# A change to a kernel

A Trainium2 kernel in Tile for eight cores. Each change is traced through the code before it is run; then its result is given, and at the end why.

## The inputs

From the reference program:

~~~python
kernel_name = 'mk_adaln_ffn_d2_seqx_r4_bd82c9'
~~~

The reference program's inputs, by name, type and shape, before any split over the cores:

~~~text
x: bfloat16 [64, 64, 1024]
cond_128: bfloat16 [64, 128]
fside_S_0: bfloat16 [64]
L0_cond_weight: bfloat16 [64, 16, 9]
L0_cond_c_weight: bfloat16 [64, 128]
L0_ffn_W_base: bfloat16 [1024, 1024]
L0_ffn_b_base: bfloat16 [1024]
L0_ffn_W_router: bfloat16 [8, 1024]
L0_ffn_lora_A: bfloat16 [8, 16, 1024]
L0_ffn_lora_B: bfloat16 [8, 1024, 16]
L1_cond_W0: bfloat16 [128, 128]
L1_cond_b0: bfloat16 [128]
L1_cond_W1: bfloat16 [128, 128]
L1_cond_b1: bfloat16 [128]
L1_cond_W2: bfloat16 [128, 8]
L1_cond_b2: bfloat16 [8]
L1_cond_weight: bfloat16 [8, 64, 64, 1]
L1_cond_bias_k: bfloat16 [8, 64]
L1_ffn_W_base: bfloat16 [1024, 1024]
L1_ffn_b_base: bfloat16 [1024]
L1_ffn_W_gate: bfloat16 [8, 1024]
L1_ffn_W_thr: bfloat16 [1024]
L1_ffn_b_thr: bfloat16 [1]
L1_ffn_A_w: bfloat16 [8, 16, 1024]
L1_ffn_B_w: bfloat16 [8, 1024, 16]
~~~

## The kernel

This version passes the check below.

~~~python
from concourse import mybir
import concourse.bass as bass
from contextlib import ExitStack
from concourse.libnrt import PhysicalAddress, get_dma_mask_from_physical, logical_to_physical_core_id
BF = mybir.dt.bfloat16
F32 = mybir.dt.float32
ALU = mybir.AluOpType
ACTF = mybir.ActivationFunctionType
AX = mybir.AxisListType
ALL = ("core_a", "core_b", "hbm")
P = 128
NS = 8
C = 64
L = 1024
KB = 8
XW = 1032
PA = 652
PB = 640
GO = 140
BIG = 3.0e38
CHUNKS = [(q, h * 512, 512) for q in range(3) for h in range(2)] + [(3, 0, 512), (3, 512, 256), (3, 768, 256)]
def input_shard_spec():
    return {
        "x": (ALL, None, None),
        "cond_128": (ALL, None),
        "L0_ffn_W_base": (None, ALL),
        "L0_ffn_W_router": (None, ALL),
        "L0_ffn_lora_A": (None, None, ALL),
        "L0_ffn_lora_B": (None, ALL, None),
        "L1_ffn_W_base": (None, ALL),
        "L1_ffn_W_gate": (None, ALL),
        "L1_ffn_W_thr": (ALL,),
        "L1_ffn_A_w": (None, None, ALL),
        "L1_ffn_B_w": (None, ALL, None),
    }
def kernel(tc, ins, outs):
    nc = tc.nc
    out = outs[0]
    groups = [list(range(8))]
    x = ins["x"]
    with (
        tc.sbuf_pool(name="const", bufs=1) as cp,
        tc.sbuf_pool(name="small", bufs=4) as sp,
        tc.psum_pool(name="pc", bufs=2) as pc,
        tc.psum_pool(name="pm", bufs=4) as pm,
        tc.psum_pool(name="ph", bufs=1) as ph,
        tc.psum_pool(name="pt", bufs=1) as pt,
        ExitStack() as stack,
    ):
        wta = [cp.tile([P, KB, PA], BF, name=f"wta{i}") for i in range(2)]
        wtb = [cp.tile([P, KB, PB], BF, name=f"wtb{i}") for i in range(2)]
        land = [cp.tile([P, 8, n], BF, name=f"land{i}") for i, (_, _, n) in enumerate(CHUNKS)]
        nch = len(CHUNKS)
        cc = stack.enter_context(tc.collective(
            replica_groups=groups, shared_outs=[*(t[:] for t in wta + wtb + land)], sems=nch + 4,
        ))
        order = stack.enter_context(tc.manual_schedule())
        gmask = cp.tile([C, 4], BF, name="gmask")
        nc.gpsimd.memset(gmask[:], 1.0)
        nc.gpsimd.affine_select(
            out=gmask[:], in_=gmask[:], compare_op=ALU.is_ge, fill=0.0, base=0,
            pattern=[[-16, 4]], channel_multiplier=1,
        )
        nc.gpsimd.affine_select(
            out=gmask[:], in_=gmask[:], compare_op=ALU.is_ge, fill=0.0, base=15,
            pattern=[[16, 4]], channel_multiplier=-1,
        )
        ident = cp.tile([P, P], BF, name="ident")
        nc.gpsimd.memset(ident[:], 1.0)
        nc.gpsimd.affine_select(
            out=ident[:], in_=ident[:], compare_op=ALU.is_equal, fill=0.0, base=0,
            pattern=[[-1, P]], channel_multiplier=1,
        )
        xt = [cp.tile([P, n, XW], BF, name=f"xx{i}") for i, n in enumerate((2, 2, 4))]
        xs = [(xt[0], 0), (xt[0], 1), (xt[1], 0), (xt[1], 1), (xt[2], 0), (xt[2], 1), (xt[2], 2), (xt[2], 3)]
        for t in xt:
            nc.vector.memset(t[:, :, 0:4], 0.0)
            nc.vector.memset(t[:, :, 1026:XW], 0.0)
        def load_x(eng, i, up):
            s = (slice(0, 2), slice(2, 4), slice(4, 8))[i]
            lo, o = (C, 3) if up else (0, 4)
            eng.dma_start(out=xt[i][lo:lo + C, :, o:o + L], in_=x[s].rearrange("n c l -> c n l"))
        cwn = cp.tile([C, 16, 9], BF, name="cwn")
        wn = [cp.tile([P, 8, P], BF, name=f"wn{i}") for i in range(2)]
        an = [cp.tile([P, P], BF, name=f"an{i}") for i in range(2)]
        bn = [cp.tile([P, 8, 16], BF, name=f"bn{i}") for i in range(2)]
        rn = [cp.tile([8 + i, P], BF, name=f"rn{i}") for i in range(2)]
        condn = cp.tile([NS, P], BF, name="condn")
        ccwn = cp.tile([C, P], BF, name="ccwn")
        fsb = cp.tile([P, C], BF, name="fsb")
        wc0 = cp.tile([P, P], BF, name="wc0")
        wc1 = cp.tile([P, P], BF, name="wc1")
        wc2 = cp.tile([P, 8], BF, name="wc2")
        bc0 = cp.tile([P, 1], BF, name="bc0")
        bc1 = cp.tile([P, 1], BF, name="bc1")
        b2b = cp.tile([P, 8], BF, name="b2b")
        wk = cp.tile([P, 4, C], BF, name="wk")
        bk = cp.tile([8, C], BF, name="bk")
        bth = cp.tile([P, 1], BF, name="bth")
        bb = [cp.tile([P, L], BF, name=f"bb{i}") for i in range(2)]
        nc.sync.dma_start(out=cwn[:], in_=ins["L0_cond_weight"][:, :, :])
        load_x(nc.scalar, 0, True)
        load_x(nc.sync, 0, False)
        nc.scalar.dma_start(out=wn[0][:], in_=ins["L0_ffn_W_base"].rearrange("(p b) d -> p b d", b=8))
        nc.sync.dma_start(out=an[0][:], in_=ins["L0_ffn_lora_A"].rearrange("e r d -> (e r) d"))
        nc.scalar.dma_start(out=rn[0][:], in_=ins["L0_ffn_W_router"][:, :])
        load_x(nc.sync, 1, False)
        load_x(nc.scalar, 1, True)
        load_x(nc.sync, 2, False)
        load_x(nc.scalar, 2, True)
        nc.gpsimd.dma_start(out=condn[:], in_=ins["cond_128"][:, :])
        nc.gpsimd.dma_start(out=ccwn[:], in_=ins["L0_cond_c_weight"][:, :])
        nc.gpsimd.dma_start(out=fsb[:], in_=ins["fside_S_0"][:].partition_broadcast(P))
        nc.gpsimd.dma_start(out=bn[0][:], in_=ins["L0_ffn_lora_B"].rearrange("e o r -> o e r"))
        nc.sync.dma_start(out=wc0[:], in_=ins["L1_cond_W0"][:, :])
        nc.sync.dma_start(out=bc0[:], in_=ins["L1_cond_b0"][:].rearrange("(p a) -> p a", a=1))
        nc.sync.dma_start(out=wc1[:], in_=ins["L1_cond_W1"][:, :])
        nc.sync.dma_start(out=bc1[:], in_=ins["L1_cond_b1"][:].rearrange("(p a) -> p a", a=1))
        nc.sync.dma_start(out=wc2[:], in_=ins["L1_cond_W2"][:, :])
        nc.sync.dma_start(out=b2b[:], in_=ins["L1_cond_b2"][:].partition_broadcast(P))
        pay = [cp.tile([P, PA + PB], BF, name=f"pay{i}") for i in range(2)]
        for i in range(2):
            nc.vector.memset(pay[i][:, P + 8 + i:GO], 0.0)
        def shard_transpose(i):
            tw = pm.tile([P, 8, P], BF, name="mm")
            for b in range(8):
                nc.tensor.transpose(tw[:, b, :], wn[i][:, b, :], ident[:])
            nr = 8 + i
            ta = pt.tile([P, P + 16], BF, name="t")
            nc.tensor.transpose(ta[:, 0:P], an[i][:], ident[:])
            nc.tensor.transpose(ta[:, P:P + nr], rn[i][:], ident[0:nr, 0:nr])
            d0 = pay[i][:, GO:PA].rearrange("d (p b) -> d b p", b=8)
            nc.scalar.copy(d0, tw[:, :, 0:64])
            nc.vector.tensor_copy(pay[i][:, 0:P + nr], ta[:, 0:P + nr])
            d1 = pay[i][:, PA:PA + 512].rearrange("d (p b) -> d b p", b=8)
            nc.vector.tensor_copy(d1, tw[:, :, 64:128])
        def shard_b(i):
            tb = pt.tile([P, P], BF, name="t")
            nc.tensor.transpose(tb[:], bn[i][:].rearrange("o e r -> o (e r)"), ident[:])
            nc.vector.tensor_copy(pay[i][:, PA + 512:PA + PB], tb[:])
        def gather(i, part):
            dst = (wta, wtb)[part][i]
            src = pay[i][:, 0:PA] if part == 0 else pay[i][:, PA:PA + PB]
            sem = cc.sems[nch + 2 * i + part]
            inc = cc.remote_dma_broadcast_einops(dst[:], src, remote_sem=sem, repeat="R p f -> S p R f")
            cc.wait_inc(sem, inc, acquire=[dst[:]])
        wrep = cp.tile([C, 10, 4, 16], BF, name="wrep")
        nc.vector.memset(wrep[:, 9], 0.0)
        nc.vector.tensor_tensor(
            wrep[:, 0:9], cwn[:].rearrange("c i k -> c k i").unsqueeze(2).to_broadcast([C, 9, 4, 16]),
            gmask[:].unsqueeze(1).unsqueeze(3).to_broadcast([C, 9, 4, 16]), op=ALU.mult,
        )
        tcw = pt.tile([P, 5, C], BF, name="t")
        for m in range(5):
            nc.tensor.transpose(
                tcw[:, m, :], wrep[:, 2 * m:2 * m + 2].rearrange("c k g i -> c (k g i)"), ident[0:C, 0:C]
            )
        cw = cp.tile([P, 5, C], BF, name="cw")
        nc.vector.tensor_copy(cw[:], tcw[:])
        y0 = [cp.tile([P, KB, P], BF, name=f"y0_{q}") for q in range(4)]
        sbc = cp.tile([P, NS * C], F32, name="sbc")
        def conv(q, hb):
            pcv = pm.tile([P, 4, P], F32, name="mm")
            for b in range(4):
                kb = hb * 4 + b
                for s in range(2):
                    t, j = xs[2 * q + s]
                    for m in range(5):
                        o = kb * P + 2 * m
                        nc.tensor.matmul(
                            pcv[:, b, s * C:(s + 1) * C], lhsT=t[:, j, o:o + P], rhs=cw[:, m, :],
                            start=(m == 0), stop=(m == 4),
                        )
            return pcv
        def conv_out(q, hb, pcv):
            nc.vector.tensor_tensor(
                y0[q][:, hb * 4:hb * 4 + 4, :], pcv[:],
                sbc[:, q * P:(q + 1) * P].unsqueeze(1).to_broadcast([P, 4, P]), op=ALU.add,
            )
        c00 = conv(0, 0)
        tct = pt.tile([P, 80], BF, name="t")
        nc.tensor.transpose(tct[:, 0:8], condn[:], ident[0:8, 0:8])
        nc.tensor.transpose(tct[:, 8:72], ccwn[:], ident[0:C, 0:C])
        ct = cp.tile([P, 72], BF, name="ct")
        nc.vector.tensor_copy(ct[:], tct[:, 0:72])
        condT, ccwT = ct[:, 0:8], ct[:, 8:72]
        shard_transpose(0)
        c01 = conv(0, 1)
        ps = ph.tile([P, NS, C], F32, name="h")
        for n in range(NS):
            nc.tensor.matmul(ps[:, n, :], lhsT=ct[:, n:n + 1].to_broadcast([P, P]), rhs=ccwT, start=True, stop=True)
        nc.vector.tensor_tensor(
            sbc[:].rearrange("p (n c) -> p n c", c=C), ps[:], fsb[:].unsqueeze(1).to_broadcast([P, NS, C]), op=ALU.add
        )
        conv_out(0, 0, c00)
        conv_out(0, 1, c01)
        gather(0, 0)
        c10 = conv(1, 0)
        shard_b(0)
        gather(0, 1)
        nc.gpsimd.dma_start(out=bb[0][:], in_=ins["L0_ffn_b_base"][:].partition_broadcast(P))
        nc.gpsimd.dma_start(out=wn[1][:], in_=ins["L1_ffn_W_base"].rearrange("(p b) d -> p b d", b=8))
        nc.gpsimd.dma_start(out=an[1][:], in_=ins["L1_ffn_A_w"].rearrange("e r d -> (e r) d"))
        nc.gpsimd.dma_start(out=rn[1][0:8, :], in_=ins["L1_ffn_W_gate"][:, :])
        nc.gpsimd.dma_start(out=rn[1][8:9, :], in_=ins["L1_ffn_W_thr"][:].rearrange("(a c) -> a c", a=1))
        nc.gpsimd.dma_start(out=bn[1][:], in_=ins["L1_ffn_B_w"].rearrange("e o r -> o e r"))
        nc.gpsimd.dma_start(out=bb[1][:], in_=ins["L1_ffn_b_base"][:].partition_broadcast(P))
        nc.sync.dma_start(
            out=wk[:], in_=ins["L1_cond_weight"].rearrange("(a k) o i z -> (k o) a (i z)", k=2)
        )
        nc.sync.dma_start(out=bk[:], in_=ins["L1_cond_bias_k"][:, :])
        nc.sync.dma_start(out=bth[:], in_=ins["L1_ffn_b_thr"][:].partition_broadcast(P))
        conv_out(1, 0, c10)
        c11 = conv(1, 1)
        conv_out(1, 1, c11)
        p1 = ph.tile([P, 8], F32, name="h")
        nc.tensor.matmul(p1[:], lhsT=wc0[:], rhs=condT, start=True, stop=True)
        h1 = cp.tile([P, 8], BF, name="h1")
        nc.scalar.activation(h1[:], p1[:], ACTF.Gelu, bias=bc0[:])
        c20 = conv(2, 0)
        conv_out(2, 0, c20)
        p2 = ph.tile([P, 8], F32, name="h")
        nc.tensor.matmul(p2[:], lhsT=wc1[:], rhs=h1[:], start=True, stop=True)
        h2 = cp.tile([P, 8], BF, name="h2")
        nc.scalar.activation(h2[:], p2[:], ACTF.Gelu, bias=bc1[:])
        c21 = conv(2, 1)
        conv_out(2, 1, c21)
        p3 = ph.tile([P, 8, 8], F32, name="h")
        for n in range(NS):
            nc.tensor.matmul(p3[:, n, :], lhsT=h2[:, n:n + 1].to_broadcast([P, P]), rhs=wc2[:], start=True, stop=True)
        lg = cp.tile([P, 8, 8], F32, name="lg")
        nc.vector.tensor_tensor(lg[:], p3[:], b2b[:].unsqueeze(1).to_broadcast([P, 8, 8]), op=ALU.add)
        lmx = cp.tile([P, 8], F32, name="lmx")
        nc.vector.reduce_max(lmx[:], lg[:], axis=AX.X)
        nc.vector.tensor_tensor(lg[:], lg[:], lmx[:].unsqueeze(2).to_broadcast([P, 8, 8]), op=ALU.subtract)
        nc.scalar.activation(lg[:], lg[:], ACTF.Exp)
        c30 = conv(3, 0)
        conv_out(3, 0, c30)
        lsm = cp.tile([P, 8], F32, name="lsm")
        nc.vector.reduce_sum(lsm[:], lg[:], axis=AX.X)
        nc.vector.reciprocal(lsm[:], lsm[:])
        att = cp.tile([P, 8, 8], F32, name="att")
        nc.vector.tensor_tensor(att[:], lg[:], lsm[:].unsqueeze(2).to_broadcast([P, 8, 8]), op=ALU.mult)
        attb = cp.tile([P, 64], BF, name="attb")
        nc.vector.tensor_copy(attb[:], att[:].rearrange("p n k -> p (n k)"))
        attP = cp.tile([P, 4, 8], F32, name="attP")
        av = att[:].rearrange("p (q s) k -> p q s k", s=2)
        nc.vector.tensor_copy(attP[0:C], av[0:C, :, 0, :])
        nc.vector.tensor_copy(attP[C:P], av[C:P, :, 1, :])
        nbth = cp.tile([P, 1], F32, name="nbth")
        nc.vector.tensor_scalar(nbth[:], bth[:], -1.0, None, op0=ALU.mult)
        c31 = conv(3, 1)
        conv_out(3, 1, c31)
        xb = cp.tile([P, 4, L], BF, name="xb")
        def residual(eng, q):
            for s, o in ((0, 4), (1, 3)):
                t, j = xs[2 * q + s]
                r = slice(s * C, (s + 1) * C)
                eng.tensor_tensor(xb[r, q, :], t[r, j, o:o + L], bb[0][r, :], op=ALU.add)
        aggb = cp.tile([P, NS * C], F32, name="aggb")
        attT = cp.tile([8, NS, P], BF, name="attT")
        def aggb_1():
            tat = pt.tile([8, NS, P], BF, name="t")
            for n in range(NS):
                nc.tensor.transpose(tat[:, n, :], attb[:, 8 * n:8 * n + 8], ident[:])
            nc.scalar.copy(attT[:], tat[:])
        def aggb_2():
            pab = pc.tile([P, NS * C], F32, name="cv")
            for n in range(NS):
                nc.tensor.matmul(pab[:, n * C:(n + 1) * C], lhsT=attT[:, n, :], rhs=bk[:], start=True, stop=True)
            nc.scalar.copy(aggb[:], pab[:])
        wkd = cp.tile([P, 4, 2, C], BF, name="wkd")
        wkT = cp.tile([P, 8, C], BF, name="wkT")
        prod = cp.tile([P, 4, C, 8], F32, name="prod")
        aggw = cp.tile([P, 4, C], F32, name="aggw")
        aggd = cp.tile([P, 4, 2, C], BF, name="aggd")
        def aggw_1():
            nc.vector.tensor_copy(wkd[:], wk[:].unsqueeze(2).to_broadcast([P, 4, 2, C]))
            twk = pt.tile([P, 4, 2, C], BF, name="t")
            for a in range(4):
                nc.tensor.transpose(
                    twk[:, a].rearrange("p k o -> p (k o)"), wkd[:, a].rearrange("p d i -> p (d i)"), ident[:]
                )
            nc.scalar.copy(wkT[:], twk[:].rearrange("p a k o -> p (a k) o"))
        def aggw_2():
            for q in range(4):
                nc.gpsimd.tensor_tensor(
                    prod[:, q], wkT[:].rearrange("p k o -> p o k"),
                    attP[:, q].unsqueeze(1).to_broadcast([P, C, 8]), op=ALU.mult,
                )
        def aggw_3():
            nc.vector.memset(aggd[:], 0.0)
            nc.vector.reduce_sum(aggw[:], prod[:], axis=AX.X)
            nc.vector.tensor_copy(aggd[0:C, :, 0, :], aggw[0:C])
            nc.vector.tensor_copy(aggd[C:P, :, 1, :], aggw[C:P])
        def lora_gate(layer, yt):
            nr = 8 + layer
            hp = ph.tile([P, P + 16], F32, name="h")
            for kb in range(KB):
                nc.tensor.matmul(
                    hp[:, 0:P + nr], lhsT=yt[:, kb, :], rhs=wta[layer][:, kb, 0:P + nr],
                    start=(kb == 0), stop=(kb == KB - 1),
                )
            lt = sp.tile([P, 16], F32, name="lt")
            nc.vector.tensor_copy(lt[:, 0:nr], hp[:, P:P + nr])
            nmx = sp.tile([P, 1], F32, name="nmx")
            ex = sp.tile([P, 8], F32, name="ex")
            w = sp.tile([P, 8], F32, name="w")
            ws = sp.tile([P, 1], F32, name="ws")
            if layer == 0:
                m8 = sp.tile([P, 8], F32, name="m8")
                nc.vector.max(m8[:], lt[:, 0:8])
                nc.vector.tensor_scalar(nmx[:], m8[:, 0:1], -1.0, None, op0=ALU.mult)
                nc.scalar.activation(ex[:], lt[:, 0:8], ACTF.Exp, bias=nmx[:])
                nc.vector.memset(m8[:, 2:8], BIG)
                mr = sp.tile([P, 8], F32, name="mr")
                nc.vector.match_replace(mr[:], m8[:], lt[:, 0:8], BIG)
                nc.vector.scalar_tensor_tensor(
                    w[:], mr[:], BIG, ex[:], op0=ALU.is_ge, op1=ALU.mult, accum_out=ws[:]
                )
            else:
                es = sp.tile([P, 1], F32, name="es")
                ez = sp.tile([P, 1], F32, name="ez")
                nc.vector.reduce_max(nmx[:], lt[:, 0:8], axis=AX.X, negate=True)
                nc.scalar.activation(ez[:], lt[:, 8:9], ACTF.Exp, bias=nbth[:], scale=-1.0)
                nc.scalar.activation(ex[:], lt[:, 0:8], ACTF.Exp, bias=nmx[:], accum_out=es[:])
                nc.vector.tensor_scalar(ez[:], ez[:], 1.0, None, op0=ALU.add)
                nc.vector.reciprocal(ez[:], ez[:])
                nc.vector.tensor_scalar(ez[:], ez[:], es[:], 0.125, op0=ALU.mult, op1=ALU.mult)
                nc.vector.tensor_scalar(w[:], ex[:], ez[:], 0.0, op0=ALU.subtract, op1=ALU.max)
                nc.vector.reduce_sum(ws[:], w[:], axis=AX.X)
                nc.vector.scalar_tensor_tensor(ws[:], ws[:], 0.0, ws[:], op0=ALU.is_equal, op1=ALU.add)
            rs = sp.tile([P, 1], F32, name="rs")
            nc.vector.reciprocal(rs[:], ws[:])
            nc.vector.tensor_scalar(w[:], w[:], rs[:], 2.0, op0=ALU.mult, op1=ALU.mult)
            hw = sp.tile([P, 8, 16], BF, name="hw")
            nc.vector.tensor_tensor(
                hw[:], hp[:, 0:P].rearrange("p (e r) -> p e r", r=16),
                w[:].unsqueeze(2).to_broadcast([P, 8, 16]), op=ALU.mult,
            )
            return hw
        def ffn(layer, yt, pieces, extra=()):
            hw = lora_gate(layer, yt)
            extra = list(extra)
            accs = []
            hT = None
            def base(acc, c0, n, kb):
                w = wta[layer][:, kb, GO + c0:GO + c0 + n] if c0 < 512 else wtb[layer][:, kb, c0 - 512:c0 - 512 + n]
                nc.tensor.matmul(acc[:, 0:n], lhsT=yt[:, kb, :], rhs=w, start=(kb == 0), stop=False)
            def finish(acc, c0, n, evict):
                nc.tensor.matmul(
                    acc[:, 0:n], lhsT=hT[:], rhs=wtb[layer][:, c0 // P:(c0 + n) // P, 512:PB], start=False, stop=True
                )
                evict(acc[:, 0:n], c0, n)
            for i, (c0, n, evict) in enumerate(pieces):
                acc = pm.tile([P, 512], F32, name="mm")
                for kb in range(KB):
                    base(acc, c0, n, kb)
                    if i == 1 and kb == 2:
                        ht = pt.tile([P, P], BF, name="t")
                        nc.tensor.transpose(ht[:], hw[:].rearrange("p e r -> p (e r)"), ident[:])
                        hT = sp.tile([P, P], BF, name="hT")
                        nc.scalar.copy(hT[:], ht[:])
                    if i == 1 and kb == 5:
                        finish(*accs[0])
                if i == 0:
                    accs.append((acc, c0, n, evict))
                else:
                    finish(acc, c0, n, evict)
                if extra:
                    extra.pop(0)()
            for e in extra:
                e()
        x1 = [cp.tile([P, L], BF, name=f"x1_{q}") for q in range(4)]
        x1b = [cp.tile([P, L], BF, name=f"x1b_{q}") for q in range(4)]
        def layer0(q, extra=()):
            def evict(acc, c0, n):
                nc.vector.tensor_tensor(x1[q][:, c0:c0 + n], acc, xb[:, q, c0:c0 + n], op=ALU.add)
            ffn(0, y0[q], [(0, 512, evict), (512, 512, evict)], extra)
            nc.gpsimd.tensor_tensor(x1b[q][:], x1[q][:], bb[1][:], op=ALU.add)
        def mix(q):
            for hb in range(2):
                pcv = pc.tile([P, 4, P], F32, name="cv")
                for b in range(4):
                    kb = hb * 4 + b
                    nc.tensor.matmul(
                        pcv[:, b, :], lhsT=x1[q][:, kb * P:(kb + 1) * P],
                        rhs=aggd[:, q].rearrange("p d o -> p (d o)"), start=True, stop=True,
                    )
                nc.vector.tensor_tensor(
                    y0[q][:, hb * 4:hb * 4 + 4, :], pcv[:],
                    aggb[:, q * P:(q + 1) * P].unsqueeze(1).to_broadcast([P, 4, P]), op=ALU.add,
                )
        def layer1(q):
            pieces = []
            for i, (cq, c0, n) in enumerate(CHUNKS):
                if cq == q:
                    def evict(acc, c0, n, i=i):
                        nc.vector.tensor_tensor(land[i][:, 0, :], acc, x1b[q][:, c0:c0 + n], op=ALU.add)
                    pieces.append((c0, n, evict))
            ffn(1, y0[q], pieces)
        residual(nc.vector, 0)
        layer0(0, [lambda: (aggb_1(), residual(nc.vector, 1)), lambda: (aggw_1(), aggw_2())])
        shard_transpose(1)
        layer0(1, [lambda: (aggb_2(), shard_b(1)), lambda: aggw_3()])
        gather(1, 0)
        gather(1, 1)
        residual(nc.gpsimd, 2)
        mix(0)
        layer0(2)
        residual(nc.vector, 3)
        mix(1)
        layer1(0)
        layer0(3)
        mix(2)
        layer1(1)
        mix(3)
        layer1(2)
        layer1(3)
        outv = out.rearrange("(R q s) c l -> q (s c) R l", q=4, s=2)
        def phys(rank, arm):
            chip = arm.logical - arm.logical % 8
            return logical_to_physical_core_id(chip + rank, arm.node_id_4, trn_type="TRN2")
        for arm in tc.SwitchCoreId([mybir.EngineType.Pool, mybir.EngineType.SP], n=256):
            me = arm.logical % 8
            root = phys(0, arm)
            if me == 0:
                cc.wait_entry_barrier(synchronizes=[land[0][:]])
                total = sum(get_dma_mask_from_physical(phys(r, arm), root).bit_count() for r in range(1, 8))
                for i, (q, c0, n) in enumerate(CHUNKS):
                    cc.wait_inc(cc.sems[i], total, acquire=[land[i][:]])
                    nc.sync.dma_start(out=outv[q, :, :, c0:c0 + n], in_=land[i][:])
            else:
                to = PhysicalAddress.from_phys(root, node_id=arm.node_id_4)
                mask = get_dma_mask_from_physical(phys(me, arm), root)
                for i in range(nch):
                    cc.remote_dma(
                        land[i][:, me, :], land[i][:, 0, :], remote_sem=cc.sems[i],
                        pid=to.pnc, routing_id=to.rid, dma_engine_mask=mask,
                    )
~~~

## The check

Each version is built for the chip and then run in the instruction-level simulator with its race detector on. The run must end, and the outputs must be finite and agree with the reference within bounds. A version can fail by a data race, a semaphore race, a deadlock, NaN or inf, wrong values, a read of memory that it has not written, or a refusal by the build. The simulator fills memory that was never written with NaN and refuses most reads of bytes that still belong to an earlier tile. Tile gives a tile its slot at its first write; tiles of one tag take their slots in the order in which the code first writes them, while other ready work may be reordered; a deadlock over slots is found when the kernel is built.

## Change 1, to the kernel above

~~~diff
--- before.py
+++ after.py
@@ -41,9 +41,8 @@
     with (
         tc.sbuf_pool(name="const", bufs=1) as cp,
         tc.sbuf_pool(name="small", bufs=4) as sp,
-        tc.psum_pool(name="pc", bufs=2) as pc,
-        tc.psum_pool(name="pm", bufs=4) as pm,
-        tc.psum_pool(name="ph", bufs=1) as ph,
+        tc.psum_pool(name="pm", bufs=5) as pm,
+        tc.psum_pool(name="ph", bufs=2) as ph,
         tc.psum_pool(name="pt", bufs=1) as pt,
         ExitStack() as stack,
     ):
@@ -55,6 +54,15 @@
             replica_groups=groups, shared_outs=[*(t[:] for t in wta + wtb + land)], sems=nch + 4,
         ))
         order = stack.enter_context(tc.manual_schedule())
+        zero = cp.tile([P, 512], BF, name="zero")
+        nc.vector.memset(zero[:], 0.0)
+        junk = cp.tile([P, 1], F32, name="junk")
+        nc.scalar.activation(junk[:], zero[:, 0:1], ACTF.Gelu)
+        def warm(n):
+            pw = ph.tile([P, 512], F32, name="h")
+            for _ in range(n):
+                nc.tensor.matmul(pw[:], lhsT=zero[:, 0:P], rhs=zero[:], start=True, stop=True)
+        warm(6)
         gmask = cp.tile([C, 4], BF, name="gmask")
         nc.gpsimd.memset(gmask[:], 1.0)
         nc.gpsimd.affine_select(
@@ -71,6 +79,17 @@
             out=ident[:], in_=ident[:], compare_op=ALU.is_equal, fill=0.0, base=0,
             pattern=[[-1, P]], channel_multiplier=1,
         )
+        kmask = cp.tile([C, 8], BF, name="kmask")
+        def build_kmask():
+            nc.gpsimd.memset(kmask[:], 1.0)
+            nc.gpsimd.affine_select(
+                out=kmask[:], in_=kmask[:], compare_op=ALU.is_ge, fill=0.0, base=0,
+                pattern=[[-8, 8]], channel_multiplier=1,
+            )
+            nc.gpsimd.affine_select(
+                out=kmask[:], in_=kmask[:], compare_op=ALU.is_ge, fill=0.0, base=7,
+                pattern=[[8, 8]], channel_multiplier=-1,
+            )
         xt = [cp.tile([P, n, XW], BF, name=f"xx{i}") for i, n in enumerate((2, 2, 4))]
         xs = [(xt[0], 0), (xt[0], 1), (xt[1], 0), (xt[1], 1), (xt[2], 0), (xt[2], 1), (xt[2], 2), (xt[2], 3)]
         for t in xt:
@@ -95,7 +114,7 @@
         bc1 = cp.tile([P, 1], BF, name="bc1")
         b2b = cp.tile([P, 8], BF, name="b2b")
         wk = cp.tile([P, 4, C], BF, name="wk")
-        bk = cp.tile([8, C], BF, name="bk")
+        bkn = cp.tile([C, C], BF, name="bkn")
         bth = cp.tile([P, 1], BF, name="bth")
         bb = [cp.tile([P, L], BF, name=f"bb{i}") for i in range(2)]
         nc.sync.dma_start(out=cwn[:], in_=ins["L0_cond_weight"][:, :, :])
@@ -112,12 +131,21 @@
         nc.gpsimd.dma_start(out=ccwn[:], in_=ins["L0_cond_c_weight"][:, :])
         nc.gpsimd.dma_start(out=fsb[:], in_=ins["fside_S_0"][:].partition_broadcast(P))
         nc.gpsimd.dma_start(out=bn[0][:], in_=ins["L0_ffn_lora_B"].rearrange("e o r -> o e r"))
+        build_kmask()
         nc.sync.dma_start(out=wc0[:], in_=ins["L1_cond_W0"][:, :])
+        nc.sync.dma_start(
+            out=wk[:], in_=ins["L1_cond_weight"].rearrange("(a k) o i z -> (k o) a (i z)", k=2)
+        )
         nc.sync.dma_start(out=bc0[:], in_=ins["L1_cond_b0"][:].rearrange("(p a) -> p a", a=1))
         nc.sync.dma_start(out=wc1[:], in_=ins["L1_cond_W1"][:, :])
         nc.sync.dma_start(out=bc1[:], in_=ins["L1_cond_b1"][:].rearrange("(p a) -> p a", a=1))
         nc.sync.dma_start(out=wc2[:], in_=ins["L1_cond_W2"][:, :])
         nc.sync.dma_start(out=b2b[:], in_=ins["L1_cond_b2"][:].partition_broadcast(P))
+        nc.sync.dma_start(
+            out=bkn[:].rearrange("(n k) o -> n k o", k=8),
+            in_=ins["L1_cond_bias_k"][:, :].unsqueeze(0).to_broadcast([8, 8, C]),
+        )
+        nc.sync.dma_start(out=bth[:], in_=ins["L1_ffn_b_thr"][:].partition_broadcast(P))
         pay = [cp.tile([P, PA + PB], BF, name=f"pay{i}") for i in range(2)]
         for i in range(2):
             nc.vector.memset(pay[i][:, P + 8 + i:GO], 0.0)
@@ -177,14 +205,16 @@
                 y0[q][:, hb * 4:hb * 4 + 4, :], pcv[:],
                 sbc[:, q * P:(q + 1) * P].unsqueeze(1).to_broadcast([P, 4, P]), op=ALU.add,
             )
+        warm(2)
         c00 = conv(0, 0)
+        shard_transpose(0)
         tct = pt.tile([P, 80], BF, name="t")
         nc.tensor.transpose(tct[:, 0:8], condn[:], ident[0:8, 0:8])
         nc.tensor.transpose(tct[:, 8:72], ccwn[:], ident[0:C, 0:C])
         ct = cp.tile([P, 72], BF, name="ct")
         nc.vector.tensor_copy(ct[:], tct[:, 0:72])
         condT, ccwT = ct[:, 0:8], ct[:, 8:72]
-        shard_transpose(0)
+        gather(0, 0)
         c01 = conv(0, 1)
         ps = ph.tile([P, NS, C], F32, name="h")
         for n in range(NS):
@@ -192,24 +222,18 @@
         nc.vector.tensor_tensor(
             sbc[:].rearrange("p (n c) -> p n c", c=C), ps[:], fsb[:].unsqueeze(1).to_broadcast([P, NS, C]), op=ALU.add
         )
+        shard_b(0)
         conv_out(0, 0, c00)
         conv_out(0, 1, c01)
-        gather(0, 0)
-        c10 = conv(1, 0)
-        shard_b(0)
-        gather(0, 1)
-        nc.gpsimd.dma_start(out=bb[0][:], in_=ins["L0_ffn_b_base"][:].partition_broadcast(P))
         nc.gpsimd.dma_start(out=wn[1][:], in_=ins["L1_ffn_W_base"].rearrange("(p b) d -> p b d", b=8))
         nc.gpsimd.dma_start(out=an[1][:], in_=ins["L1_ffn_A_w"].rearrange("e r d -> (e r) d"))
         nc.gpsimd.dma_start(out=rn[1][0:8, :], in_=ins["L1_ffn_W_gate"][:, :])
         nc.gpsimd.dma_start(out=rn[1][8:9, :], in_=ins["L1_ffn_W_thr"][:].rearrange("(a c) -> a c", a=1))
+        gather(0, 1)
+        nc.gpsimd.dma_start(out=bb[0][:], in_=ins["L0_ffn_b_base"][:].partition_broadcast(P))
         nc.gpsimd.dma_start(out=bn[1][:], in_=ins["L1_ffn_B_w"].rearrange("e o r -> o e r"))
         nc.gpsimd.dma_start(out=bb[1][:], in_=ins["L1_ffn_b_base"][:].partition_broadcast(P))
-        nc.sync.dma_start(
-            out=wk[:], in_=ins["L1_cond_weight"].rearrange("(a k) o i z -> (k o) a (i z)", k=2)
-        )
-        nc.sync.dma_start(out=bk[:], in_=ins["L1_cond_bias_k"][:, :])
-        nc.sync.dma_start(out=bth[:], in_=ins["L1_ffn_b_thr"][:].partition_broadcast(P))
+        c10 = conv(1, 0)
         conv_out(1, 0, c10)
         c11 = conv(1, 1)
         conv_out(1, 1, c11)
@@ -234,6 +258,9 @@
         nc.vector.reduce_max(lmx[:], lg[:], axis=AX.X)
         nc.vector.tensor_tensor(lg[:], lg[:], lmx[:].unsqueeze(2).to_broadcast([P, 8, 8]), op=ALU.subtract)
         nc.scalar.activation(lg[:], lg[:], ACTF.Exp)
+        wkd = cp.tile([P, 4, 2, C], BF, name="wkd")
+        wkT = cp.tile([P, 8, C], BF, name="wkT")
+        nc.vector.tensor_copy(wkd[:], wk[:].unsqueeze(2).to_broadcast([P, 4, 2, C]))
         c30 = conv(3, 0)
         conv_out(3, 0, c30)
         lsm = cp.tile([P, 8], F32, name="lsm")
@@ -241,14 +268,21 @@
         nc.vector.reciprocal(lsm[:], lsm[:])
         att = cp.tile([P, 8, 8], F32, name="att")
         nc.vector.tensor_tensor(att[:], lg[:], lsm[:].unsqueeze(2).to_broadcast([P, 8, 8]), op=ALU.mult)
-        attb = cp.tile([P, 64], BF, name="attb")
-        nc.vector.tensor_copy(attb[:], att[:].rearrange("p n k -> p (n k)"))
+        attb = cp.tile([P, P], BF, name="attb")
+        nc.vector.memset(attb[:, C:P], 0.0)
+        nc.vector.tensor_copy(attb[:, 0:C], att[:].rearrange("p n k -> p (n k)"))
         attP = cp.tile([P, 4, 8], F32, name="attP")
         av = att[:].rearrange("p (q s) k -> p q s k", s=2)
         nc.vector.tensor_copy(attP[0:C], av[0:C, :, 0, :])
         nc.vector.tensor_copy(attP[C:P], av[C:P, :, 1, :])
         nbth = cp.tile([P, 1], F32, name="nbth")
         nc.vector.tensor_scalar(nbth[:], bth[:], -1.0, None, op0=ALU.mult)
+        twk = pt.tile([P, 4, 2, C], BF, name="t")
+        for a in range(4):
+            nc.tensor.transpose(
+                twk[:, a].rearrange("p k o -> p (k o)"), wkd[:, a].rearrange("p d i -> p (d i)"), ident[:]
+            )
+        nc.scalar.copy(wkT[:], twk[:].rearrange("p a k o -> p (a k) o"))
         c31 = conv(3, 1)
         conv_out(3, 1, c31)
         xb = cp.tile([P, 4, L], BF, name="xb")
@@ -258,41 +292,28 @@
                 r = slice(s * C, (s + 1) * C)
                 eng.tensor_tensor(xb[r, q, :], t[r, j, o:o + L], bb[0][r, :], op=ALU.add)
         aggb = cp.tile([P, NS * C], F32, name="aggb")
-        attT = cp.tile([8, NS, P], BF, name="attT")
+        attT = cp.tile([P, P], BF, name="attT")
+        bkd = cp.tile([P, NS, C], BF, name="bkd")
         def aggb_1():
-            tat = pt.tile([8, NS, P], BF, name="t")
-            for n in range(NS):
-                nc.tensor.transpose(tat[:, n, :], attb[:, 8 * n:8 * n + 8], ident[:])
+            tat = pt.tile([P, P], BF, name="t")
+            nc.tensor.transpose(tat[:], attb[:], ident[:])
             nc.scalar.copy(attT[:], tat[:])
         def aggb_2():
-            pab = pc.tile([P, NS * C], F32, name="cv")
-            for n in range(NS):
-                nc.tensor.matmul(pab[:, n * C:(n + 1) * C], lhsT=attT[:, n, :], rhs=bk[:], start=True, stop=True)
+            pab = pm.tile([P, NS * C], F32, name="mm")
+            nc.tensor.matmul(pab[:], lhsT=attT[:], rhs=bkd[:].rearrange("p n o -> p (n o)"), start=True, stop=True)
             nc.scalar.copy(aggb[:], pab[:])
-        wkd = cp.tile([P, 4, 2, C], BF, name="wkd")
-        wkT = cp.tile([P, 8, C], BF, name="wkT")
         prod = cp.tile([P, 4, C, 8], F32, name="prod")
         aggw = cp.tile([P, 4, C], F32, name="aggw")
         aggd = cp.tile([P, 4, 2, C], BF, name="aggd")
-        def aggw_1():
-            nc.vector.tensor_copy(wkd[:], wk[:].unsqueeze(2).to_broadcast([P, 4, 2, C]))
-            twk = pt.tile([P, 4, 2, C], BF, name="t")
-            for a in range(4):
-                nc.tensor.transpose(
-                    twk[:, a].rearrange("p k o -> p (k o)"), wkd[:, a].rearrange("p d i -> p (d i)"), ident[:]
-                )
-            nc.scalar.copy(wkT[:], twk[:].rearrange("p a k o -> p (a k) o"))
-        def aggw_2():
-            for q in range(4):
-                nc.gpsimd.tensor_tensor(
-                    prod[:, q], wkT[:].rearrange("p k o -> p o k"),
-                    attP[:, q].unsqueeze(1).to_broadcast([P, C, 8]), op=ALU.mult,
-                )
-        def aggw_3():
-            nc.vector.memset(aggd[:], 0.0)
-            nc.vector.reduce_sum(aggw[:], prod[:], axis=AX.X)
-            nc.vector.tensor_copy(aggd[0:C, :, 0, :], aggw[0:C])
-            nc.vector.tensor_copy(aggd[C:P, :, 1, :], aggw[C:P])
+        def agg_prod(eng, q):
+            eng.tensor_tensor(
+                prod[:, q], wkT[:].rearrange("p k o -> p o k"),
+                attP[:, q].unsqueeze(1).to_broadcast([P, C, 8]), op=ALU.mult,
+            )
+        def agg_sum(q):
+            nc.vector.reduce_sum(aggw[:, q], prod[:, q], axis=AX.X)
+            nc.vector.tensor_copy(aggd[0:C, q, 0, :], aggw[0:C, q])
+            nc.vector.tensor_copy(aggd[C:P, q, 1, :], aggw[C:P, q])
         def lora_gate(layer, yt):
             nr = 8 + layer
             hp = ph.tile([P, P + 16], F32, name="h")
@@ -339,48 +360,48 @@
                 w[:].unsqueeze(2).to_broadcast([P, 8, 16]), op=ALU.mult,
             )
             return hw
-        def ffn(layer, yt, pieces, extra=()):
-            hw = lora_gate(layer, yt)
-            extra = list(extra)
-            accs = []
-            hT = None
-            def base(acc, c0, n, kb):
-                w = wta[layer][:, kb, GO + c0:GO + c0 + n] if c0 < 512 else wtb[layer][:, kb, c0 - 512:c0 - 512 + n]
-                nc.tensor.matmul(acc[:, 0:n], lhsT=yt[:, kb, :], rhs=w, start=(kb == 0), stop=False)
-            def finish(acc, c0, n, evict):
-                nc.tensor.matmul(
-                    acc[:, 0:n], lhsT=hT[:], rhs=wtb[layer][:, c0 // P:(c0 + n) // P, 512:PB], start=False, stop=True
-                )
-                evict(acc[:, 0:n], c0, n)
-            for i, (c0, n, evict) in enumerate(pieces):
-                acc = pm.tile([P, 512], F32, name="mm")
-                for kb in range(KB):
-                    base(acc, c0, n, kb)
-                    if i == 1 and kb == 2:
-                        ht = pt.tile([P, P], BF, name="t")
-                        nc.tensor.transpose(ht[:], hw[:].rearrange("p e r -> p (e r)"), ident[:])
-                        hT = sp.tile([P, P], BF, name="hT")
-                        nc.scalar.copy(hT[:], ht[:])
-                    if i == 1 and kb == 5:
-                        finish(*accs[0])
-                if i == 0:
-                    accs.append((acc, c0, n, evict))
-                else:
-                    finish(acc, c0, n, evict)
-                if extra:
-                    extra.pop(0)()
-            for e in extra:
-                e()
+        class Ffn:
+            def __init__(self, layer, yt, pieces):
+                self.layer, self.yt, self.pieces = layer, yt, pieces
+                self.accs = {}
+            def gate(self):
+                self.hw = lora_gate(self.layer, self.yt)
+            def base(self, i, lo=0, hi=KB):
+                c0, n, _ = self.pieces[i]
+                if lo == 0:
+                    self.accs[i] = pm.tile([P, 512], F32, name="mm")
+                wa, wb = wta[self.layer], wtb[self.layer]
+                for kb in range(lo, hi):
+                    w = wa[:, kb, GO + c0:GO + c0 + n] if c0 < 512 else wb[:, kb, c0 - 512:c0 - 512 + n]
+                    nc.tensor.matmul(self.accs[i][:, 0:n], lhsT=self.yt[:, kb, :], rhs=w, start=(kb == 0), stop=False)
+            def turn(self):
+                ht = pt.tile([P, P], BF, name="t")
+                nc.tensor.transpose(ht[:], self.hw[:].rearrange("p e r -> p (e r)"), ident[:])
+                self.hT = sp.tile([P, P], BF, name="hT")
+                nc.scalar.copy(self.hT[:], ht[:])
+            def finish(self, i):
+                c0, n, evict = self.pieces[i]
+                acc = self.accs[i][:, 0:n]
+                b = wtb[self.layer][:, c0 // P:(c0 + n) // P, 512:PB]
+                nc.tensor.matmul(acc, lhsT=self.hT[:], rhs=b, start=False, stop=True)
+                evict(acc, c0, n)
+            def tail(self):
+                self.base(1, 0, 4)
+                self.turn()
+                self.base(1, 4, 8)
+                self.finish(0)
+                self.finish(1)
         x1 = [cp.tile([P, L], BF, name=f"x1_{q}") for q in range(4)]
         x1b = [cp.tile([P, L], BF, name=f"x1b_{q}") for q in range(4)]
-        def layer0(q, extra=()):
+        def layer0(q):
             def evict(acc, c0, n):
                 nc.vector.tensor_tensor(x1[q][:, c0:c0 + n], acc, xb[:, q, c0:c0 + n], op=ALU.add)
-            ffn(0, y0[q], [(0, 512, evict), (512, 512, evict)], extra)
-            nc.gpsimd.tensor_tensor(x1b[q][:], x1[q][:], bb[1][:], op=ALU.add)
+            return Ffn(0, y0[q], [(0, 512, evict), (512, 512, evict)])
+        def add_b1(eng, q):
+            eng.tensor_tensor(x1b[q][:], x1[q][:], bb[1][:], op=ALU.add)
         def mix(q):
             for hb in range(2):
-                pcv = pc.tile([P, 4, P], F32, name="cv")
+                pcv = pm.tile([P, 4, P], F32, name="mm")
                 for b in range(4):
                     kb = hb * 4 + b
                     nc.tensor.matmul(
@@ -398,25 +419,82 @@
                     def evict(acc, c0, n, i=i):
                         nc.vector.tensor_tensor(land[i][:, 0, :], acc, x1b[q][:, c0:c0 + n], op=ALU.add)
                     pieces.append((c0, n, evict))
-            ffn(1, y0[q], pieces)
+            return Ffn(1, y0[q], pieces)
+        f0 = [layer0(q) for q in range(4)]
+        f1 = [layer1(q) for q in range(4)]
+        nc.gpsimd.memset(bkd[:], 0.0)
+        nc.vector.memset(aggd[:], 0.0)
+        nc.gpsimd.tensor_tensor(
+            bkd[0:C], bkn[:].unsqueeze(1).to_broadcast([C, NS, C]),
+            kmask[:].unsqueeze(2).to_broadcast([C, NS, C]), op=ALU.mult,
+        )
+        f0[0].gate()
+        aggb_1()
+        agg_prod(nc.vector, 0)
+        agg_sum(0)
         residual(nc.vector, 0)
-        layer0(0, [lambda: (aggb_1(), residual(nc.vector, 1)), lambda: (aggw_1(), aggw_2())])
+        f0[0].base(0)
+        aggb_2()
         shard_transpose(1)
-        layer0(1, [lambda: (aggb_2(), shard_b(1)), lambda: aggw_3()])
+        f0[1].gate()
         gather(1, 0)
+        shard_b(1)
         gather(1, 1)
+        for q in (1, 2, 3):
+            agg_prod(nc.gpsimd, q)
         residual(nc.gpsimd, 2)
+        f0[0].tail()
+        add_b1(nc.gpsimd, 0)
+        residual(nc.vector, 1)
+        f0[1].base(0)
         mix(0)
-        layer0(2)
+        f0[1].base(1)
+        f0[1].turn()
+        f1[0].gate()
+        f0[1].finish(0)
+        f0[1].finish(1)
+        add_b1(nc.gpsimd, 1)
+        agg_sum(1)
+        f1[0].base(0)
+        f0[2].gate()
+        f1[0].tail()
+        agg_sum(2)
         residual(nc.vector, 3)
+        f0[2].base(0)
         mix(1)
-        layer1(0)
-        layer0(3)
+        f0[2].base(1)
+        f0[2].turn()
+        f1[1].gate()
+        f0[2].finish(0)
+        f0[2].finish(1)
+        add_b1(nc.vector, 2)
+        agg_sum(3)
+        f1[1].base(0)
+        f0[3].gate()
+        f1[1].tail()
+        f0[3].base(0)
         mix(2)
-        layer1(1)
+        f0[3].base(1)
+        f0[3].turn()
+        f1[2].gate()
+        f0[3].finish(0)
+        f0[3].finish(1)
+        add_b1(nc.vector, 3)
+        f1[2].base(0)
         mix(3)
-        layer1(2)
-        layer1(3)
+        f1[2].base(1)
+        f1[2].turn()
+        f1[3].gate()
+        f1[2].finish(0)
+        f1[2].finish(1)
+        f1[3].base(0)
+        f1[3].base(1, 0, 4)
+        f1[3].turn()
+        f1[3].base(1, 4, 8)
+        f1[3].finish(0)
+        f1[3].finish(1)
+        f1[3].base(2)
+        f1[3].finish(2)
         outv = out.rearrange("(R q s) c l -> q (s c) R l", q=4, s=2)
         def phys(rank, arm):
             chip = arm.logical - arm.logical % 8
~~~

### Trace

1. Hunks in order.
 - Pools: `pc` goes, `pm` becomes 5 and `ph` 2, with `pt` at 1.
 - New `zero`, `junk`, `warm` (tag "h") and `kmask`.
 - `bk` [8, C] becomes `bkn` [C, C], loaded by a broadcast DMA. The `wk` and `bth` loads move up.
 - `shard_transpose(0)`, `gather(0, 0)`, `shard_b(0)` and `gather(0, 1)` move earlier.
 - The `wkd` copy and the `twk` transposes move ahead of `conv(3, 1)`.
 - `attb` widens to [P, P] and `attT` becomes [P, P]. `bkd` is new, and `aggb_2` becomes one matmul.
 - `aggw_1`, `aggw_2` and `aggw_3` become `agg_prod` and `agg_sum` per q.
 - `ffn` becomes a class, `mix` takes tag "mm", and the final sequence is interleaved.

2. PSUM space. 5 + 2 + 1 = 8 banks. The largest tiles include `pw` at 512 fp32 = 2048 bytes, `ps` at 8·64·4 = 2048, `tw` at 8·128·2 = 2048 and `pab` at 512·4 = 2048. Each fits one bank, so eight banks are exactly filled.

3. Do the "mm" slots deadlock? Early order: c00, tw, c01, c10. Two `conv_out` calls precede c10.
 - Later: f0[0].base(0) takes A, pab B, tw C, f0[0].base(1) D, f0[1].base(0) E.
 - `mix(0)` then needs two of these slots, for example those of A and B. A was read by `finish(0)` inside `f0[0].tail()`, and B by `nc.scalar.copy(aggb[:], pab[:])`. Both are written earlier.
 - Middle: f1[0] takes two, f0[2].base(0) one, `mix(1)` two and f0[2].base(1) one. The sixth waits for f1[0]'s first, finished in `f1[0].tail()`.
 - Last: f1[3] opens 0 and 1, finishes both, then opens 2.
 No tile waits on a later reader.

4. Tags "h" and "t". `pw` has no reader and ends with its matmuls. Each `hp` is last read by the `hw` multiply in the same `gate()`. The order on "t" is `tcw`, `ta`, `tct`, `tb`, `twk`, `tat`, `ta`, `tb`, then the `ht` tiles. Each is copied out before the next is written, so one slot serves.

5. Do `hw` and `hT` survive the interleaving? After `f1[0].base(0)`, `f0[2].gate()` runs before `f1[0].tail()` turns f1[0].hw. Two `hw` tiles are live out of `bufs=4`. For `hT`, `f0[1].turn()` and the finishes come before f1[0]'s turn, so few are live. `self.hw` is per object, so no name is confused.

6. Is any x1, y0 or aggd value read early?
 - `mix(0)` overwrites y0[0] after f0[0] has done base(0), base(1) and its gate. `mix(1)` comes after `f0[1].base(1)`, `mix(2)` after f0[2]'s, and `mix(3)` after f0[3]'s.
 - Each mix(q) reads x1[q] after both finishes.
 - `agg_sum(0)` precedes `mix(0)`, 1 precedes `mix(1)`, 2 precedes `mix(2)` and 3 precedes `mix(3)`. `memset(aggd[:], 0.0)` precedes all of them.
 - `residual` for 0, 1, 2, 3 stands ahead of the finishes that read xb, and each `add_b1` ahead of its f1[q] eviction.

7. Are the gathers complete at issue? `gather(0, 0)` sends pay[0][:, 0:652]. The columns 0:136 come from `ta`, 136:140 from the memset and 140:652 from the scalar copy, all written by then. `gather(0, 1)` sends 652:1292, where 652:1164 is d1 and 1164:1292 is `shard_b(0)`, now earlier. Layer 1 follows the same order. The semaphore indices nch+2i+part stay distinct at 9 to 12.

8. Operands. `zero` is BF, and the `warm` matmuls write 512 fp32 columns. The `kmask`, `bkd` and `agg_prod` operands on gpsimd are all SBUF. `agg_sum` and the vector product start at partition 0, and the C:P copies have one input. The BF `attb` transpose writes BF PSUM, as a transpose writes its input dtype.

9. The arithmetic of the new bias product. `kmask[c, n]` keeps c − 8n ≥ 0 and 7 + 8n − c ≥ 0, so n = c // 8. attT row 8n+k holds att[n, k], and rows 64 to 127 are zero through `nc.vector.memset(attb[:, C:P], 0.0)`. bkd[64:128] is zero from its memset. The product is the old aggb, provided `bkn[8n+k, o]` holds bias row k on all 64 partitions.

10. Who writes `bkn`? Only this DMA:
 `out=bkn[:].rearrange("(n k) o -> n k o", k=8)`, from a source broadcast to [8, 8, C].
 bkn is [64, 64] BF with a 128-byte row. The destination pattern counted in rows is dim 0 step 8 count 8, dim 1 step 1 count 8, then 64 elements. Dim 1 therefore steps a whole partition. Can it fold into dim 0? The source has steps 0, 64, 1, and no printed line folds the destination's two outer dims.

11. The Trainium skill's DMA page treats this case: an SBUF-side pattern whose non-leading dim steps whole partitions builds and runs but is mis-addressed, since the partition comes from dim 0 only and later steps move along that partition's row.
 - Trip n=0: k=0 fills partition 0 bytes 0–127. k=1 goes to partition 0 bytes 128–255, past bkn's row. k=7 reaches bytes 896–1023.
 - Trip n=4: the same on partition 32. Last trip n=7: partition 56.
 So bkn receives rows on partitions 0, 8, …, 56 only. Partitions 1–7, 9–15 and the rest, 56 of 64, are never written, and 896 bytes after bkn on eight partitions are overwritten.

12. The first reader is `bkd[0:C], bkn[:].unsqueeze(1).to_broadcast([C, NS, C])` on gpsimd, reading all 64 partitions. Unwritten bytes are NaN, and NaN times a zero mask stays NaN, so the mask hides nothing. This read comes before `aggb_2`. The destination pattern also leaves its tensor, which may be met still earlier as an out-of-bounds access; both belong to one class. If the simulator follows the flat reading instead, step 9 shows the values are right.

13. The other loads. `wk` keeps its regrouping on the DRAM side, with an [P, 4, C] SBUF side whose dim 0 alone steps partitions. The moved `bth` load is unchanged. Nothing else new steps partitions in a later dim.

14. Weighing. Slots, gathers, reuse order and arithmetic close. The open fault is the `bkn` load: by the DMA rule it leaves 56 partitions unwritten and spills into neighbouring bytes. The forecast is that the run stops on an out-of-bounds access or at the gpsimd read of bkn. The main doubt is whether the simulator models the rule; a refusal by the build over the pattern is a lesser possibility.

Verdict before the run: it reads memory that it has not written, or goes out of bounds (chance of passing: 40 in 100).

### Result

The version read memory that it had not written, or went out of bounds.

~~~text
concourse.bass_interp.WorkerFailure: Worker process crashed during simulation: 1 (exit code 1), 2 (exit code 1), 3 (exit code 1), 4 (exit code 1), 5 (exit code 1), 6 (exit code 1), 7 (exit code 1), 8 (exit code 1)
Worker 1 raised ValueError: bkn_174: access pattern [[512, 8], [1, 512]] at element offset 0, with 2-byte elements, spans bytes [0, 1024) of each partition, counted from the tensor's first byte there, but the tensor's bytes there are [0, 128). On trn2 a run past the end does not wrap into the next partition: it lands on whatever is allocated after the tensor in the same one. Keep the access inside the tensor, or allocate one tensor that covers the whole range
(The other workers' errors are in this exception's `raised`, and on stderr.)
~~~

## Trying a fix

Step 11 found this fault. The message merges `k` and `o` of the `bkn` load into [1, 512], 1024 bytes in a partition where `bkn` holds 128; [512, 8] steps eight rows. The repair must reach all 64 partitions through dim 0, so each group of eight needs its own DMA.

~~~diff
--- before.py
+++ after.py
@@ -142,8 +142,6 @@
         nc.sync.dma_start(out=wc2[:], in_=ins["L1_cond_W2"][:, :])
         nc.sync.dma_start(out=b2b[:], in_=ins["L1_cond_b2"][:].partition_broadcast(P))
-        nc.sync.dma_start(
-            out=bkn[:].rearrange("(n k) o -> n k o", k=8),
-            in_=ins["L1_cond_bias_k"][:, :].unsqueeze(0).to_broadcast([8, 8, C]),
-        )
+        for n in range(NS):
+            nc.sync.dma_start(out=bkn[8 * n:8 * n + 8, :], in_=ins["L1_cond_bias_k"][:, :])
         nc.sync.dma_start(out=bth[:], in_=ins["L1_ffn_b_thr"][:].partition_broadcast(P))
         pay = [cp.tile([P, PA + PB], BF, name=f"pay{i}") for i in range(2)]
~~~

Eight loads of [8, 64] cover partitions 0 to 63 once each, and row 8n+k receives bias row k, which step 9 needs. Every destination stays inside its 128-byte row. No tile or bank is added; seven more DMAs join the sync queue, with disjoint destinations. The remaining risk is a fault in the interleaved sequence or the moved gathers that the early stop hid; the trace's slot and order counts speak against one. Chance of passing: 88 in 100.

The patched version passed the check.

The run confirms that the eight loads fill `bkn` within its rows and that nothing behind the first stop fails; the patched version was not run on a chip. The patch cures the fault and keeps the rest of the change. It gives up the single broadcast DMA for eight on the sync queue. "each group of eight needs its own DMA" is too strong: loading the eight rows once and replicating them over the 64 partitions with a matmul against a 0/1 matrix, then copying the result out of PSUM, would also give the values.

## Why change 1 failed

The rule is on the Trainium skill's DMA page: on the SBUF side the partition comes from dim 0 only, and a later dim moves along that partition's row, past its end if the run is long enough. Before the change `bk` was a [8, C] tile loaded by `out=bk[:]`, so only dim 0 stepped partitions.

A chip would be harmed (not run): by that page the 896 bytes past the row land in whatever lies after `bkn` on each of eight partitions, and the other 56 partitions of `bkn` stay unwritten.

The trace in hindsight. The forecast was right, and by the real cause, though it left 40 in 100 for a pass. Steps 10 and 11 decided it, and both hold: the 56 unwritten partitions and the 896 spilled bytes stand when recounted.

Step 12 allowed two meeting points; the result settles that the out-of-bounds access comes first, before the gpsimd read. It also settles the doubt in step 14 over whether the simulator models the rule, and rules out a refusal by the build.

The patched version passed with the slots, gathers, reuse order and bias arithmetic as steps 2 to 9 traced them.

To carry over. When a change loads or stores rows replicated or blocked over partitions, write out the SBUF-side DMA pattern dimension by dimension: if any dimension after the first steps a whole partition, reach those partitions through dim 0 instead, however short the run.
